# A change to a kernel

A Trainium2 kernel in raw Bass. Each change is traced through the code before it is run; then its result is given, and at the end why.

## The inputs

From the reference program:

~~~python
kernel_name = 'mk_lm_tower_d1_tok_ids1024_r4_7cb979'
~~~

The reference program's inputs, by name, type and shape:

~~~text
x: int32 [32, 128]
L0_tok_level_emb: float32 [32, 256]
L0_attn_w_in: float32 [512, 256]
L0_attn_b_in: float32 [512]
L0_attn_w_dt: float32 [256, 256]
L0_attn_b_dt: float32 [256]
L0_attn_A_log: float32 [256, 16]
L0_attn_w_B: float32 [16, 256]
L0_attn_b_B: float32 [16]
L0_attn_w_C: float32 [16, 256]
L0_attn_b_C: float32 [16]
L0_attn_D: float32 [256]
L0_attn_w_out: float32 [256, 256]
L0_attn_b_out: float32 [256]
L0_attn_gamma: float32 [256]
L0_attn_beta: float32 [256]
L0_ffn_router_w: float32 [8, 256]
L0_ffn_w1: float32 [8, 256, 1024]
L0_ffn_w2: float32 [8, 1024, 256]
~~~

## The kernel

This version passes the check below. Parts that the changes do not touch are left out, as marked.

~~~python
import concourse.bass as bass
from concourse import mybir
from contextlib import ExitStack
BATCH, SEQ = 32, 128
NTOK = BATCH * SEQ
LEVELS = 32
HID = 256
STATE = 16
FFN = 1024
EXPERTS = 8
TOPK = 2
CAP = max(1, int(1.25 * NTOK / EXPERTS * TOPK))
TOK_SCALE = 0.15
EPS = 1e-5
P = 128
GCH = P // STATE
GROUPS = HID // GCH
CHUNK = 512
NCHUNK = NTOK // CHUNK
TILES = CHUNK // P
COPIES = 3 * LEVELS
TT = 256
REGION = TOPK * CAP
DUMMY_ROW = EXPERTS * REGION
FTILES = (TOPK * NTOK + EXPERTS * (TT - 1)) // TT
NROWS = DUMMY_ROW + TT
XW = HID + EXPERTS + 1
INIT_PARTS = 9
DROP = 1.0e6
X_UP = 16.0
W_UP = 64.0
H_UP = 16.0
def channel_order():
    order = []
    for half in range(2):
        for row in range(P):
            strip, block, e = row // 32, (row % 32) // GCH, row % GCH
            order.append(half * P + (4 * block + strip) * GCH + e)
    return order
def program(nc, x_tok, level_emb, w_inT, b_in, w_dtT, b_dt, a_log, w_BT, b_B, w_CT, b_C, d_skip,
# ... lines 41 to 44 left out
    with ctx:
# ... lines 46 to 54 left out
        weights = sb("weights", [P, EXPERTS * 4 * WSEC], f16)
        W1H, W1L, W2H, W2L = range(4)
        def wsec(e, which, at, n):
            return weights[:, bass.ds((e * 4 + which) * WSEC + at, n)]
# ... lines 59 to 63 left out
        QN, QG = T_N // QUARTERS, GROUPS // QUARTERS
# ... lines 65 to 68 left out
        arena_n = 17472 - FFN - CHUNK
        arena = sb("arena", [P, arena_n])
        used = [0, 0]
        def part(phase, n, dt=f32):
            words = n if dt in (f32, i32) else n // 2
            at = used[phase]
            used[phase] += words
            assert used[phase] <= arena_n
            a = arena[:, at:at + words]
            return a if dt == f32 else a.bitcast(dt)
        TA, TB, TC = 0, T_N, 2 * T_N
        TDX, TZ, TRB, THB = [TC + P + k * HID for k in range(4)]
        NTAB = 2 * T_N + P + 4 * HID
        SMALL, SMALL_1 = NTAB - TC, TZ - TC
        table = part(0, NTAB, bf16)[0:COPIES, :]
        onehot = part(0, NTOK, bf16)[0:COPIES, :]
        HRING, ARING = 16, 4
        h_ring = [part(0, HRING // 2 * CHUNK), weights[:, (EXPERTS - 1) * 4 * WSEC:].bitcast(f32)]
        a_all = part(0, ARING * CHUNK)
        c_sb = part(0, CHUNK)
        z_sb = part(0, CHUNK)
# ... lines 90 to 95 stand in the diff
        x_T = [part(1, 2 * 2 * TT, f16).rearrange("p (l c t) -> p l c t", l=2, c=2) for _ in range(FR)]
        h_hi = [part(1, EXPERTS * TT, f16).rearrange("p (j t) -> p j t", j=8) for _ in range(FR)]
        h_lo = [part(1, EXPERTS * TT, f16).rearrange("p (j t) -> p j t", j=8) for _ in range(FR)]
        g_sb = [part(1, 2 * TT) for _ in range(4)]
        y_sb = [part(1, 2 * HID).rearrange("p (s n) -> p s n", s=2) for _ in range(FR)]
        def hslot(q):
            half, k = divmod(q % HRING, HRING // 2)
            return h_ring[half][:, k * CHUNK:(k + 1) * CHUNK]
        def aslot(q):
            return a_all[:, (q % ARING) * CHUNK:(q % ARING + 1) * CHUNK]
        rows4 = sb("rows4", [P, TILES, HID])
        x2T = v_sb[:, CHUNK:].rearrange("p (j c t) -> p j c t", j=2, c=2)
        payload = sb("payload", [P, TILES, XW])
        x_hi = payload[:, :, 0:HID].bitcast(f16)[:, :, 0:HID]
        x_lo = payload[:, :, 0:HID].bitcast(f16)[:, :, HID:2 * HID]
        bn6 = sb("bn6", [P, TILES, 6])
        mv = sb("mv", [P, TILES, 2])
        nrm = sb("nrm", [P, 4, TILES])
# ... lines 114 to 121 left out
        rw = sb("rw", [P, 2, EXPERTS])
        segmask = sb("segmask", [P, TILES * EXPERTS])
        row_base = sb("row_base", [P, EXPERTS])
# ... lines 125 to 130 left out
        def tmp(parts, *dims):
# ... lines 132 to 134 left out
            at = pro_at[0]
            pro_at[0] += n
            assert pro_at[0] <= 2 * WSEC
            return pro[0:parts, at:at + n]
# ... lines 139 to 162 left out
        NE = EXPERTS
# ... lines 164 to 166 left out
        cs = sb("cs", [P, TILES * NE])
        top = sb("top", [P, 3, TILES])
        hot = sb("hot", [P, TILES, 2, NE], bf16)
        dif = sb("dif", [P, TILES, NE])
        seen = sb("seen", [P, TILES + 1, 2 * NE])
        counts = sb("counts", [P, 2, TILES * 2 * NE])
        pos = sb("pos", [P, TILES, 2, NE])
        kept = sb("kept", [P, TILES, 2, NE])
        slot = sb("slot", [P, TILES, NE])
        mul1 = sb("mul1", [P, TILES, 2, NE])
        mul2 = sb("mul2", [P, TILES, 2, NE])
        red1 = sb("red1", [P, TILES, 2])
        red2 = sb("red2", [P, TILES, 2])
# ... lines 180 to 186 stand in the diff
        stage_at = [0]
        def row(n):
            at = stage_at[0]
            stage_at[0] += n
            assert stage_at[0] <= 2 * PIECE
            return stage[0:1, at:at + n]
        le = row(FT * NE).rearrange("p (i e) -> p i e", e=NE)
        le2 = row(FT * NE).rearrange("p (i e) -> p i e", e=NE)
        gt = row(NE * NT10).rearrange("p (e k) -> p e k", e=NE)
        cnt, n8, nt, ntc = row(2 * NE), row(NE), row(NE), row(NE)
        ex, bel, rw1, rw2 = row(FT), row(FT), row(FT), row(FT)
        tile_expert = sb("tile_expert", [1, FT], i32)
        tile_row = sb("tile_row", [1, FT], i32)
        tile_count = sb("tile_count", [1, 1], i32)
# ... lines 201 to 206 stand in the diff
        xbank, bbank = bank[0:2], bank[2:4] + [misc]
        ybank = ps("ybank", [P, CHUNK])
        pre = ps("pre", [P, TILES * HID])
        logit_ps = pre[:, 0:TILES * NE].rearrange("p (j e) -> p j e", e=NE)
        cnt_ps = pre[:, 64:192].rearrange("p (k f) -> p k f", k=2)
        xTp16 = misc[:, :].bitcast(f16).rearrange("p (l c t) -> p l c t", l=2, c=2)
        yb = [ybank, pre[:, 0:CHUNK], pre[:, CHUNK:2 * CHUNK]]
        ld_tok, ld_emb, ld_w, ld_p, ld_a, ld_d, ld_g = [sem(f"ld_{k}") for k in ("tok", "emb", "w", "p", "a", "d", "g")]
        consts = sem("consts")
        consts2 = sem("consts2")
        rows_init = sem("rows_init")
        vstep = sem("vstep")
        lev_out, lev_back = sem("lev_out"), sem("lev_back")
# ... lines 220 to 227 left out
        mul_v, mul_p, sum_done, v_done = sem("mul_v"), sem("mul_p"), sem("sum_done"), sem("v_done")
        pre_ready, hb_ready, var1, std1, t1_ready, h_ready = [
            sem(k) for k in ("pre_ready", "hb_ready", "var1", "std1", "t1_ready", "h_ready")]
        var2, std2, nrm2, x2_ready, hi_ready, xT_ready, xT_copied, logit_ready = [
            sem(k) for k in ("var2", "std2", "nrm2", "x2_ready", "hi_ready", "xT_ready", "xT_copied", "logit_ready")]
        hot_ready, cnt_ready, cnt_taken, route_done, scattered, h_stored = [
            sem(k) for k in ("hot_ready", "cnt_ready", "cnt_taken", "route_done", "scattered", "h_stored")]
        w_loaded = [sem("w_loaded0"), sem("w_loaded1")]
        w_hi, w_lo = sem("w_hi"), sem("w_lo")
        tiles_ready, scan_phase_over = sem("tiles_ready"), sem("scan_phase_over")
        f_in = [sem(f"f_in{k}") for k in range(FR)]
        f_tp, f_xT, f_h, f_g, f_hi, f_lo, f_y, f_tg, f_gate, f_meta, f_ys, f_out = [
            sem(f"f_{k}") for k in ("tp", "xT", "h", "g", "hi", "lo", "y", "tg", "gate", "meta", "ys", "out")]
        XPER = GROUPS + 4
# ... lines 242 to 248 stand in the diff
        S_GATE, S_STATS1, S_GAMMA, S_H = (21, 5), (10, 11, 12, 12), 13, 17
        S_STATS2, S_NORM2, S_LOW, S_CHOOSE, S_PLACE = 19, 22, 27, 30, 36
        A_STD1, A_STD2, A_NORM2, A_HIGH, A_TURNED = 16, 23, 25, 27, (28, 30)
        T_PROJECT, T_BASE, T_TURN, T_LOGITS, T_COUNT = (7, 9, 10, 11), 17, (27, 29), (29, 31), 36
        P_SEND = 11
        T_SUM = 8
        def piece_slot(k):
            return 2 + 3 * k
        def wait(eng, s, n):
            if not isinstance(n, int) or n > 0:
                eng.wait_ge(s, n)
        def chunks(eng, body):
            body(0, True, False, False)
            body(1, True, True, False)
            with eng.Fori(2, NCHUNK) as c:
# ... lines 264 to 281 stand in the diff
        @block.sync
        def _(sp_):
            dma = sp_.dma_start
            dma(x_int, x_tok).then_inc(ld_tok, 16)
            for k in range(3):
                dma(emb[k * LEVELS:(k + 1) * LEVELS, :], level_emb).then_inc(ld_emb, 16)
            for k in range(2):
                half = slice(k * HID, (k + 1) * HID)
                dma(pro_w[:, :, half], w_inT[:, half].rearrange("(c p) n -> p c n", p=P)).then_inc(ld_w, 16)
            dma(bin_b, b_in.partition_broadcast(COPIES)).then_inc(ld_w, 16)
            dma(pro_p[:, :, 0:HID], w_dtT.rearrange("(c p) n -> p c n", p=P)).then_inc(ld_p, 16)
            dma(pro_p[:, :, HID:HID + STATE], w_BT.rearrange("(c p) n -> p c n", p=P)).then_inc(ld_p, 16)
            dma(pro_p[:, :, HID + STATE:NP], w_CT.rearrange("(c p) n -> p c n", p=P)).then_inc(ld_p, 16)
# ... lines 295 to 301 left out
            sp_.wait_ge(p_hot, 1)
# ... lines 303 to 306 left out
            sp_.wait_ge(lev_out, 16)
            dma(lev_all, level_dram.rearrange("b t -> (b t)").partition_broadcast(COPIES)).then_inc(lev_back, 16)
            sp_.wait_ge(consts2, 1)
            blk = NROWS // TT // INIT_PARTS
            for k in range(INIT_PARTS):
                view = rows_dram[k * blk * TT:(k + 1) * blk * TT, :].rearrange("(t s p) w -> s p t w", p=P, s=2)
                for s in range(2):
                    dma(view[s], init_row[:, s:s + 1, :].to_broadcast([P, blk, XW])).then_inc(rows_init, 16)
            dma(out[NTOK:NTOK + TT, :].rearrange("(s p) n -> p s n", p=P), init_row[:, :, 0:HID]).then_inc(rows_init, 16)
            def load_piece(c, k):
                wait(sp_, w_lo, PIECES * c + k - 1)
                dst = stage[:, (k % 2) * PIECE:(k % 2 + 1) * PIECE]
                if k < 4:
                    src = w1[bass.ds(c, 1), (k // 2) * P:(k // 2 + 1) * P, (k % 2) * PIECE:(k % 2 + 1) * PIECE]
                    dma(dst, src.rearrange("e p n -> p (e n)")).then_inc(w_loaded[k % 2], 16)
                else:
                    src = w2[bass.ds(c, 1), (k - 4) * 2 * P:(k - 3) * 2 * P, :].rearrange("e (j p) n -> p (e j) n", p=P)
                    dma(dst.rearrange("p (j n) -> p j n", j=2), src).then_inc(w_loaded[k % 2], 16)
            def store_h(cp):
                sp_.wait_ge(h_ready, TILES * cp + TILES)
                dma(out[bass.ds(cp * CHUNK, CHUNK), :].rearrange("(j p) n -> p j n", p=P), rows4[:, :, :]).then_inc(h_stored, 16)
            def body(c, main, prev, prev2):
# ... lines 329 to 342 stand in the diff
                    sp_.wait_ge(f_meta, i - FR + 1)
                row = sp_.value_load(tile_row[0:1, bass.ds(i, 1)], min_val=0, max_val=DUMMY_ROW)
# ... lines 345 to 351 stand in the diff
            n = [0]
            def link(ins):
                ins.then_inc(consts, 1)
                n[0] += 1
                pool.wait_ge(consts, n[0])
            def diag(t, last=False):
                link(g.memset(t[:, :], 0.0))
                link(g.affine_select(out=t[:, :], in_=t[:, :], compare_op=ALU.not_equal, fill=1.0, base=0,
                                     pattern=[[-1, P]], channel_multiplier=1))
            for k in range(3):
                link(g.iota(lvl_id[k * LEVELS:(k + 1) * LEVELS, :], pattern=[[0, 1]], base=0, channel_multiplier=1,
                            allow_small_or_imprecise_dtypes=True))
                link(g.memset(not_first[k * LEVELS:(k + 1) * LEVELS, :], 0.0 if k == 0 else -1.0))
# ... lines 365 to 380 left out
            link(g.iota(tok_f[:, :], pattern=[[P, TILES]], base=-CHUNK, channel_multiplier=1,
# ... lines 382 to 384 left out
            link(g.iota(thr[:, :], pattern=[[TT, NT10]], base=0, channel_multiplier=0,
                        allow_small_or_imprecise_dtypes=True))
            link(g.iota(tile_no[:, :], pattern=[[1, FT]], base=0, channel_multiplier=0,
# ... lines 388 to 390 left out
            link(g.iota(init_row[:, :, XW - 1:XW].bitcast(i32), pattern=[[P, 2], [0, 1]], base=NTOK, channel_multiplier=1))
            pool.drain().then_inc(consts2, 1)
# ... lines 393 to 414 left out
            last_row, last_sum = pool.to_reg(DUMMY_ROW - 1), pool.to_reg(NTOK + TT - 1)
# ... lines 416 to 418 left out
            def mul(c, q):
                pool.wait_ge(scan_done, GROUPS * c + q + 1)
                if q == POOL_MULS[0]:
                    pool.wait_ge(x_copied, XPER * c + C_POS + 2)
                g.tensor_tensor(hslot(q), hslot(q), c_sb, ALU.mult).then_inc(mul_p, 1)
            def send(cp, j, k):
                if j == 0 and k == 0:
                    pool.wait_ge(route_done, cp + 1)
                    pool.reg_add(rows_sent, rows_sent, 16 * TOPK * TILES)
                    pool.wait_ge(rows_init, 16 * (2 * INIT_PARTS + 1))
                g.indirect_dma_start(
                    out=rows_dram, out_offset=bass.IndirectOffsetOnAxis(slot_i[:, j, k:k + 1], 0),
                    in_=payload[:, j, :], in_offset=None, bounds_check=last_row,
                    oob_is_err=False).then_inc(scattered, 16)
            def body(c, main, prev, prev2):
                pairs = [(j, k) for j in range(TILES) for k in range(TOPK)]
                for q in POOL_MULS:
                    if main:
                        mul(c, q)
# ... lines 438 to 444 stand in the diff
                pool.wait_ge(f_meta, i + 1)
                if not isinstance(i, int) or i > 0:
                    pool.wait_ge(f_out, sums_sent)
                pool.reg_add(sums_sent, sums_sent, 32)
                pool.wait_ge(h_stored, 16 * NCHUNK)
                for k in range(2):
                    g.indirect_dma_start(
                        out=out, out_offset=bass.IndirectOffsetOnAxis(tok_i[s][:, k:k + 1], 0),
                        in_=y_sb[s][:, k, :], in_offset=None, compute_op=ALU.add,
                        bounds_check=last_sum, oob_is_err=True).then_inc(f_out, 16)
            pool.wait_ge(tiles_ready, 1)
            tile_steps(pool, step)
# ... lines 457 to 459 left out
        def _(act):
            A = nc.scalar.activation
            act.wait_ge(p_var, 1)
            A(nrm[0:COPIES, 1, 0:1], nrm[0:COPIES, 0, 0:1], ACT.Sqrt).then_inc(p_std, 1)
            act.wait_ge(ld_a, 16)
            A(expA, expA, ACT.Exp).then_inc(p_eA, 1)
            act.wait_ge(p_abs, 1)
            A(sp[1], sp[0], ACT.Exp, scale=-1.0).then_inc(p_exp, 1)
            act.wait_ge(p_zc, 1)
            A(sp[8], sp[8], ACT.Exp).then_inc(p_ez, 1)
            def high(t, k, val, hi):
                act.wait_ge(split_val[t], k + 1)
                wait(act, table_ready[t], k)
                A(hi, val, ACT.Copy).then_inc(split_hi[t], 1)
            def middle(t, k, val, hi):
                act.wait_ge(split_rest[t], k + 1)
                A(hi, val, ACT.Copy).then_inc(split_mid[t], 1)
            def decay_quarter(k):
                act.wait_ge(p_arg, k + 1)
                A(a_val[k % 2], a_val[k % 2], ACT.Exp, scale=-1.0).then_inc(split_val["a"], 1)
# ... lines 480 to 503 left out
            def copy_decay(c, q):
                act.wait_ge(x_ready, XPER * c + xpos(q) + 1)
                wait(act, scan_done, GROUPS * c + q - (ARING - 1))
                dst = aslot(q).rearrange("p (b t) -> p b t", t=SEQ)[:, :, 1:]
                src = xbank[xpos(q) % 2][:, :].rearrange("p (b t) -> p b t", t=SEQ)[:, :, 1:]
                A(dst, src, ACT.Copy).then_inc(x_copied, 1)
            def copy_c(c):
                wait(act, mul_v, len(VEC_MULS) * c)
                wait(act, mul_p, len(POOL_MULS) * c)
                for k in range(2):
                    act.wait_ge(x_ready, XPER * c + C_POS + k + 1)
                    A(c_sb[:, k * TT:(k + 1) * TT], xbank[(C_POS + k) % 2][:, 0:TT], ACT.Copy).then_inc(x_copied, 1)
            def copy_z(c, half):
                act.wait_ge(x_ready, XPER * c + Z_POS[half] + 1)
# ... lines 518 to 525 stand in the diff
            def end_op(cp, q):
                if q == A_STD1:
                    act.wait_ge(var1, cp + 1)
                    A(nrm[:, 1, :], nrm[:, 0, :], ACT.Sqrt).then_inc(std1, 1)
                if q == A_STD2:
                    act.wait_ge(var2, cp + 1)
                    A(nrm[:, 1, :], nrm[:, 0, :], ACT.Sqrt).then_inc(std2, 1)
                if q == A_NORM2:
                    act.wait_ge(nrm2, cp + 1)
                    act.wait_ge(h_stored, 16 * (cp + 1))
                if q in (A_NORM2, A_NORM2 + 1):
                    for j in range(2 * (q - A_NORM2), 2 * (q - A_NORM2) + 2):
                        A(rows4[:, j, :], rows4[:, j, :], ACT.Identity, bias=nrm[:, 3, j:j + 1],
                          scale=nrm[:, 2, j:j + 1]).then_inc(x2_ready, 1)
                if q == A_HIGH:
                    act.wait_ge(x2_ready, TILES * cp + TILES)
                    wait(act, scattered, 16 * 2 * TILES * cp)
                    A(x_hi, rows4[:, :, :], ACT.Copy, scale=X_UP).then_inc(hi_ready, 1)
                for k in range(2):
                    if q == A_TURNED[k]:
                        act.wait_ge(xT_ready, 2 * cp + k + 1)
                        wait(act, logit_ready, 2 * cp + k)
                        A(x2T, pre[:, k * CHUNK:(k + 1) * CHUNK].rearrange("p (j c t) -> p j c t", j=2, c=2),
                          ACT.Copy).then_inc(xT_copied, 1)
            def body(c, main, prev, prev2):
                for q in range(GROUPS):
                    if main:
                        copy_decay(c, q)
                        if q == 3:
                            copy_c(c)
                        if q == 17:
                            copy_z(c, 0)
                        if q == 31:
# ... lines 559 to 572 stand in the diff
                wait(act, f_gate, i - FR + 1)
                A(tgate[s][:, :].unsqueeze(2), x_in[s][:, :, bass.ds(HID + e, 1)], ACT.Tanh, scale=0.5).then_inc(f_tg, 1)
                act.wait_ge(f_tp, i + 1)
                wait(act, f_h, 4 * (i - FR + 1))
                A(x_T[s], xTp16, ACT.Copy).then_inc(f_xT, 1)
            def activate(i, s):
                for b in range(4):
                    act.wait_ge(f_h, 4 * i + b + 1)
                    wait(act, f_lo, 4 * (i - 1) + b + 1)
                    A(g_sb[b], bank[b][:, :], ACT.Gelu, scale=1.0 / (X_UP * W_UP)).then_inc(f_g, 1)
                    act.wait_ge(f_g, 4 * i + b + 1)
                    if b == 0:
                        wait(act, f_y, i - FR + 1)
                    A(h_hi[s][:, 2 * b:2 * b + 2, :], g_sb[b].rearrange("p (j t) -> p j t", j=2), ACT.Copy,
                      scale=H_UP).then_inc(f_hi, 1)
            act.wait_ge(tiles_ready, 1)
            take_x(0, 0, 0)
            activate(0, 0)
            take_x(1, 1, 0)
            def step(m, u):
                i1, s1, _ = ahead(m, u, 1)
# ... lines 594 to 600 stand in the diff
            n = [0]
            base = [0]
            def done(ins):
                ins.then_inc(vstep, 1)
                n[0] += 1
            def after():
                dve.wait_ge(vstep, base[0] + n[0])
            def link(ins):
                done(ins)
                after()
            dve.wait_ge(ld_emb, 48)
            link(v.tensor_scalar(h0[:, :], emb[:, :], TOK_SCALE, None, ALU.mult))
            link(v.bn_stats(bn6[0:COPIES, 0, :], h0[:, :]))
            link(v.bn_aggr(mv[0:COPIES, 0, :], bn6[0:COPIES, 0, :]))
            v.tensor_scalar(nrm[0:COPIES, 0, 0:1], mv[0:COPIES, 0, 1:2], EPS, None, ALU.add).then_inc(p_var, 1)
# ... lines 616 to 618 left out
            link(v.reciprocal(nrm[0:COPIES, 2, 0:1], nrm[0:COPIES, 1, 0:1]))
            v.tensor_scalar(x0[:, :], h0[:, :], mv[0:COPIES, 0, 0:1], nrm[0:COPIES, 2, 0:1], ALU.subtract, ALU.mult).then_inc(p_x0, 1)
# ... lines 621 to 682 left out
            def table_op(q):
# ... lines 684 to 710 left out
                if q == 25:
                    v.tensor_scalar(onehot[:, CHUNK:], lev_all[:, CHUNK:], lvl_id[:, :], None, ALU.is_equal).then_inc(onehot_ready, 1)
# ... lines 713 to 723 left out
            v.tensor_scalar(onehot[:, 0:CHUNK], lev_all[:, 0:CHUNK], lvl_id[:, :], None, ALU.is_equal).then_inc(onehot_ready, 1)
# ... lines 725 to 728 left out
            def scan(c, q):
                dve.wait_ge(x_copied, XPER * c + xpos(q) + 1)
                dve.wait_ge(b_ready, GROUPS * c + q + 1)
                if q % 4 == 0:
                    wait(dve, sum_done, 8 * c + q // 4 - HRING // 4 + 1)
                v.tensor_tensor_scan(hslot(q), aslot(q), bbank[q % 3][:, :], 0.0, ALU.mult, ALU.add).then_inc(scan_done, 1)
            def mul(c, q):
                dve.wait_ge(scan_done, GROUPS * c + q + 1)
                dve.wait_ge(x_copied, XPER * c + C_POS + 2)
                v.tensor_tensor(hslot(q), hslot(q), c_sb, ALU.mult).then_inc(mul_v, 1)
            def gate_z(c, half):
                dve.wait_ge(sum_done, 8 * c + 4 * half + 4)
                dve.wait_ge(x_copied, XPER * c + Z_POS[half] + 1)
                wait(dve, pre_ready, 4 * c)
                v.tensor_tensor(v_sb[:, half * CHUNK:(half + 1) * CHUNK], ybank[:, :],
                                z_sb, ALU.mult).then_inc(v_done, 1)
            def weight_lo(c, k):
                dve.wait_ge(w_hi, PIECES * c + k + 1)
                hi, lo, at = (W1H, W1L, k * PIECE) if k < 4 else (W2H, W2L, (k - 4) * PIECE)
                v.scalar_tensor_tensor(wsec(c, lo, at, PIECE), stage[:, (k % 2) * PIECE:(k % 2 + 1) * PIECE], W_UP,
                                       wsec(c, hi, at, PIECE), ALU.mult, ALU.subtract).then_inc(w_lo, 1)
# ... lines 750 to 756 left out
            def variance(ready):
                after()
                v.tensor_scalar(nrm[:, 0, :], mv[:, :, 1], EPS, None, ALU.add).then_inc(ready, 1)
            def end_op(cp, q):
# ... lines 761 to 775 left out
                if q == S_H - 1:
                    dve.wait_ge(std1, cp + 1)
                    done(v.reciprocal(nrm[:, 2, :], nrm[:, 1, :]))
                if q in (S_H, S_H + 1):
# ... lines 780 to 783 left out
                    for j in range(2 * (q - S_H), 2 * (q - S_H) + 2):
                        v.scalar_tensor_tensor(rows4[:, j, :], rows4[:, j, :], nrm[:, 2, j:j + 1],
# ... lines 786 to 794 left out
                if q == S_NORM2:
                    dve.wait_ge(std2, cp + 1)
                    done(v.reciprocal(nrm[:, 2, :], nrm[:, 1, :]))
                if q == S_NORM2 + 1:
                    after()
                    v.scalar_tensor_tensor(nrm[:, 3, :], mv[:, :, 0], -1.0, nrm[:, 2, :], ALU.mult,
# ... lines 801 to 816 left out
            def choose(cp, i):
# ... lines 818 to 836 left out
                elif i == 11:
                    done(v.tensor_tensor(payload[:, :, HID:HID + NE], dif[:, :, :],
                                         top[:, 2, :].unsqueeze(2).to_broadcast([P, TILES, NE]), ALU.mult))
                    done(v.tensor_scalar(tok_f[:, :], tok_f[:, :], float(CHUNK), None, ALU.add))
# ... lines 841 to 843 left out
            def place(cp, i):
# ... lines 845 to 857 left out
                elif i == 6:
                    done(v.tensor_copy(seen[:, 0, :], seen[:, TILES, :]))
                    done(v.tensor_scalar(kept[:, :, :, :].rearrange(flat), pos[:, :, :, :].rearrange(flat), float(CAP), None, ALU.min))
# ... lines 861 to 865 left out
                elif i == 8:
                    done(v.tensor_tensor(slot[:, :, :], slot[:, :, :], row_base[:, :].unsqueeze(1).to_broadcast([P, TILES, NE]), ALU.add))
                    done(v.tensor_scalar(drop[:, :, :], red2[:, :, :], float(CAP), DROP, ALU.is_gt, ALU.mult))
# ... lines 869 to 880 left out
                i = 2 * (q - S_PLACE) + odd
                if 0 <= i < PLACE_STEPS:
                    place(cp, i)
            def body(c, main, prev, prev2):
                for q in range(GROUPS):
                    if main:
                        scan(c, q)
                    if prev:
                        routing(c - 1, q, 0)
                    if prev2:
                        routing(c - 2, q + GROUPS, 0)
                    if prev and q == 0:
# ... lines 893 to 899 stand in the diff
                        if not prev:
# ... lines 901 to 907 stand in the diff
                        end_op(c - 1, q)
                        routing(c - 1, q, 1)
                    if prev2:
                        routing(c - 2, q + GROUPS, 1)
            LN_STEPS, CHOOSE_COUNT, PLACE_COUNT = TILES + (1 + TILES) + 1, 14, 15
            PER_BODY = 2 * LN_STEPS + CHOOSE_COUNT + PLACE_COUNT
            body(0, True, False, False)
            body(1, True, True, False)
            before = n[0]
            with dve.Fori(2, NCHUNK) as c:
                base[0] = (c - 2) * PER_BODY + before
                n[0] = 0
                body(c, True, True, True)
                assert n[0] == PER_BODY, n[0]
            n[0] = before + PER_BODY * (NCHUNK - 2)
            base[0] = 0
            body(NCHUNK, False, True, True)
            body(NCHUNK + 1, False, False, True)
            link(v.tensor_scalar(cnt[:, :], seen[0:1, TILES, :], float(CAP), None, ALU.min))
            link(v.tensor_tensor(n8[:, :], cnt[:, 0:NE], cnt[:, NE:2 * NE], ALU.add))
            link(v.tensor_tensor(gt[:, :, :], n8[:, :].unsqueeze(2).to_broadcast([1, NE, NT10]),
                                 thr[:, :].unsqueeze(1).to_broadcast([1, NE, NT10]), ALU.is_gt))
            link(v.tensor_reduce(nt[:, :], gt[:, :, :], AX.X, ALU.add))
            link(v.tensor_tensor_scan(ntc[:, :], one8[:, :], nt[:, :], 0.0, ALU.mult, ALU.add))
            link(v.tensor_tensor(le[:, :, :], tile_no[:, :].unsqueeze(2).to_broadcast([1, FT, NE]), ntc[:, :].unsqueeze(1).to_broadcast([1, FT, NE]), ALU.is_ge))
            link(v.tensor_tensor(le2[:, :, :], le[:, :, :], nt[:, :].unsqueeze(1).to_broadcast([1, FT, NE]), ALU.mult))
            link(v.tensor_reduce(ex[:, :], le[:, :, :], AX.X, ALU.add))
            link(v.tensor_reduce(bel[:, :], le2[:, :, :], AX.X, ALU.add))
            link(v.tensor_tensor(rw1[:, :], tile_no[:, :], bel[:, :], ALU.subtract))
            link(v.tensor_scalar(rw2[:, :], ex[:, :], float(REGION), None, ALU.mult))
            link(v.scalar_tensor_tensor(bel[:, :], rw1[:, :], float(TT), rw2[:, :], ALU.mult, ALU.add))
            link(v.tensor_scalar(tile_row[:, :], bel[:, :], float(DUMMY_ROW), None, ALU.min))
# ... lines 940 to 946 stand in the diff
                    if b == 0:
                        wait(dve, f_y, i - FR + 1)
                    pair = "p (j t) -> p j t"
                    v.scalar_tensor_tensor(h_lo[s][:, 2 * b:2 * b + 2, :], g_sb[b].rearrange(pair, j=2), H_UP,
                                           h_hi[s][:, 2 * b:2 * b + 2, :], ALU.mult, ALU.subtract).then_inc(f_lo, 1)
            def meta(i, s, m):
                back = 0.5 / (H_UP * W_UP)
                dve.wait_ge(f_tg, i + 1)
                wait(dve, f_ys, i - FR + 1)
                v.tensor_scalar(gate[s][:, :], tgate[s][:, :], back, back, ALU.mult, ALU.add).then_inc(f_gate, 1)
                dve.wait_ge(f_in[s], 16 * (m + 1))
                wait(dve, f_out, 32 * (i - FR + 1))
                v.tensor_copy(tok_i[s][:, :].unsqueeze(2), x_in[s][:, :, XW - 1:XW].bitcast(i32)).then_inc(f_meta, 1)
            def evacuate(i, s):
                dve.wait_ge(f_y, i + 1)
                dve.wait_ge(f_gate, i + 1)
                wait(dve, f_out, 32 * (i - FR + 1))
                last = None
                for k in range(2):
                    last = v.tensor_scalar(y_sb[s][:, k, :], yb[s][:, k * HID:(k + 1) * HID], gate[s][:, k:k + 1], None, ALU.mult)
                last.then_inc(f_ys, 1)
            meta(0, 0, 0)
            low_half(0, 0)
            meta(1, 1, 0)
            def step(m, u):
                i, s, _ = ahead(m, u, 0)
                i1, s1, _ = ahead(m, u, 1)
                i2, s2, m2 = ahead(m, u, 2)
# ... lines 975 to 981 stand in the diff
            pe.wait_ge(consts2, 1)
            pe.wait_ge(p_x0, 1)
            for k in range(2):
                last = nc.tensor.transpose(misc[:, k * COPIES:(k + 1) * COPIES], x0[:, k * P:(k + 1) * P], ident[0:COPIES, 0:COPIES])
            last.then_inc(p_x0T, 1)
            pe.wait_ge(p_x0Ts, 1)
            pe.wait_ge(ld_w, 48)
            for k in range(2):
                last = mm(ybank[0:COPIES, 0:HID], rowsT[:, k, :], pro_w[:, k, 0:HID], start=(k == 0), stop=(k == 1))
            last.then_inc(p_xs, 1)
            for k in range(2):
                last = mm(zbank[0:COPIES, 0:HID], rowsT[:, k, :], pro_w[:, k, HID:], start=(k == 0), stop=(k == 1))
# ... lines 994 to 1003 left out
            def c0(c):
                return isinstance(c, int) and c == 0
            def hot_cols(c, at, n):
                return onehot[:, bass.ds(c * CHUNK + at, n)]
            def expand(c, pos_, lhsT, at=0, n=CHUNK):
                wait(pe, x_copied, XPER * c + pos_ - 1)
                mm(xbank[pos_ % 2][:, 0:n], lhsT, hot_cols(c, at, n), start=True, stop=True).then_inc(x_ready, 1)
            def expand_decay(c, q):
# ... lines 1012 to 1018 left out
                if q == 3:
                    for k in range(2):
                        expand(c, C_POS + k, table[:, TC:TC + P], k * TT, TT)
# ... lines 1022 to 1025 left out
            def expand_input(c, q):
                if c0(c) and q % QG == 0:
                    pe.wait_ge(table_ready["b"], q // QG + 1)
                wait(pe, scan_done, GROUPS * c + (q - 2 if q > 2 else (-1, 0, -2)[q]))
                mm(bbank[q % 3][:, :], table[:, TB + q * P:TB + (q + 1) * P], hot_cols(c, 0, CHUNK),
                   start=True, stop=True).then_inc(b_ready, 1)
            def sum_states(c, b):
                half, blk = b // 4, b % 4
                if blk == 0:
                    wait(pe, v_done, 2 * c + half)
                    mm(ybank[:, :], table[:, TDX + half * P:TDX + (half + 1) * P], hot_cols(c, 0, CHUNK), start=True, stop=False)
                q1 = 4 * b + 4
                pe.wait_ge(mul_v, len(VEC_MULS) * c + muls_before(VEC_MULS, q1))
# ... lines 1039 to 1041 left out
                last.then_inc(sum_done, 1)
            def project_out(cp, j):
# ... lines 1044 to 1047 left out
                for half in range(2):
                    at = half * CHUNK + j * P
                    mm(o, v_sb[:, at:at + P], wo[:, half, :], start=(half == 0), stop=False)
# ... lines 1051 to 1056 left out
            def turn_x2(cp, part_):
                pe.wait_ge(x2_ready, TILES * cp + 2 * part_ + 2)
                for j in (2 * part_, 2 * part_ + 1):
                    for k in range(2):
                        at = j * HID + k * P
                        last = nc.tensor.transpose(pre[:, at:at + P], rows4[:, j, k * P:(k + 1) * P], ident[:, :])
# ... lines 1063 to 1074 left out
            def body(c, main, prev, prev2):
                if main and not prev2:
                    pe.wait_ge(onehot_ready, c + 1)
                if prev and not prev2:
                    pe.wait_ge(ld_g, 48)
                for q in range(GROUPS):
                    if main:
                        for k in ((0, 1) if q == 0 else (q + 1,)):
                            if k < GROUPS:
# ... lines 1084 to 1087 left out
                    if prev:
                        if q < T_SUM and q % 4 == 0:
                            sum_states(c - 1, (q + GROUPS - T_SUM) // 4)
                        for j in range(TILES):
                            if q == T_PROJECT[j]:
                                project_out(c - 1, j)
                        if q == T_BASE:
                            row_base_terms(c - 1)
                        for k in range(2):
                            if q == T_TURN[k]:
                                turn_x2(c - 1, k)
                            if q == T_LOGITS[k]:
                                logits(c - 1, k)
                    if prev2 and q + GROUPS == T_COUNT:
# ... lines 1102 to 1110 stand in the diff
                pe.wait_ge(f_in[s], 16 * (m + 1))
                wait(pe, f_xT, i)
                for k in range(2):
                    halves = x_in[s][:, k, 0:HID].bitcast(f16)
                    for l in range(2):
                        for c in range(2):
                            last = nc.tensor.transpose(xTp16[:, l, c, k * P:(k + 1) * P],
                                                       halves[:, l * HID + c * P:l * HID + (c + 1) * P], ident16[:, :])
                last.then_inc(f_tp, 1)
            def first_product(i, s):
                e = expert_of(i)
                pe.wait_ge(f_xT, i + 1)
                for j in range(8):
# ... lines 1124 to 1126 left out
                    o = bank[b][:, (j % 2) * TT:(j % 2 + 1) * TT]
                    for c in range(2):
                        at = c * FFN + j * P
                        wh, wl = wsec(e, W1H, at, P), wsec(e, W1L, at, P)
# ... lines 1131 to 1135 left out
            def second_product(i, s):
                e = expert_of(i)
                pe.wait_ge(f_lo, 4 * i + 4)
                wait(pe, f_ys, i - FR + 1)
                for k in range(2):
                    o = yb[s][:, k * HID:(k + 1) * HID]
                    for j in range(8):
                        hh, hl = h_hi[s][:, j, k * P:(k + 1) * P], h_lo[s][:, j, k * P:(k + 1) * P]
                        wh, wl = wsec(e, W2H, j * HID, HID), wsec(e, W2L, j * HID, HID)
                        mm(o, hh, wh, start=(j == 0), stop=False)
                        mm(o, hh, wl, start=False, stop=False)
                        last = mm(o, hl, wh, start=False, stop=(j == 7))
                last.then_inc(f_y, 1)
            turn_rows(0, 0, 0)
            first_product(0, 0)
            turn_rows(1, 1, 0)
            def step(m, u):
# ... lines 1153 to 1158 stand in the diff
            tile_steps(pe, step)
def kernel(**inputs):
    import numpy as np
    import concourse.bacc as bacc
    from concourse.bass_utils import run_bass_kernel_spmd
    order = np.array(channel_order())
    a = {k: np.asarray(v) for k, v in inputs.items()}
    z_rows = HID + order
    w_in = np.concatenate([a["L0_attn_w_in"][:HID], a["L0_attn_w_in"][z_rows]], axis=0)
    b_in = np.concatenate([a["L0_attn_b_in"][:HID], a["L0_attn_b_in"][z_rows]], axis=0)
    laid = {
        "x_tok": a["x"], "level_emb": a["L0_tok_level_emb"], "w_inT": w_in.T, "b_in": b_in,
        "w_dtT": a["L0_attn_w_dt"].T, "b_dt": a["L0_attn_b_dt"], "a_log": a["L0_attn_A_log"],
# ... lines 1172 to 1182 left out
    out = nc.dram_tensor("out_0", (NTOK + TT, HID), mybir.dt.float32, kind="ExternalOutput").ap()
    program(nc, *args, out)
    r = run_bass_kernel_spmd(nc, [arrays], core_ids=[0])
    return r.results[0]["out_0"][:NTOK].reshape(BATCH, SEQ, HID)
~~~

## The check

Each version is built for the chip and then run in the instruction-level simulator with its race detector on. The run must end, and the outputs must be finite and agree with the reference within bounds. A version can fail by a data race, a semaphore race, a deadlock, NaN or inf, wrong values, a read of memory that it has not written, or a refusal by the build. The simulator fills memory that was never written with NaN and refuses most reads of bytes that still belong to an earlier tile.

## Change 1, to the kernel above

~~~diff
--- before.py
+++ after.py
@@ -90,6 +90,7 @@
         v_sb = part(0, 2 * CHUNK)
         PIECE = FFN // 2
         PIECES = 8
+        stage_word = used[0]
         stage = part(0, 2 * PIECE)
         FR = 3
         x_in = [part(1, 2 * XW).rearrange("p (s w) -> p s w", s=2) for _ in range(FR)]
@@ -180,7 +181,7 @@
         drop = sb("drop", [P, TILES, 2])
         slot_i = sb("slot_i", [P, TILES, 2], i32)
         NT10 = REGION // TT
-        FT = FTILES + FR
+        FT = -(-FTILES // FR) * FR + FR
         thr = sb("thr", [1, NT10])
         tile_no = sb("tile_no", [1, FT])
         one8 = sb("one8", [1, NE])
@@ -201,6 +202,7 @@
         tgate = [part(1, 2) for k in range(FR)]
         gate = [part(1, 2) for k in range(FR)]
         tok_i = [part(1, 2, i32) for k in range(FR)]
+        assert used[1] <= stage_word
         bank = [ps(f"bank{k}", [P, CHUNK]) for k in range(4)]
         zbank = bank[0]
         misc = ps("misc", [P, CHUNK])
@@ -242,7 +244,7 @@
         def xpos(q):
             return q if q < 4 else (q + 2 if q < 18 else q + 3)
         C_POS, Z_POS = 4, (20, 35)
-        VEC_MULS = [q for q in range(GROUPS) if q % 4 == 3 and q not in (19,)]
+        VEC_MULS = [q for q in range(7, GROUPS, 4)]
         POOL_MULS = [q for q in range(GROUPS) if q not in VEC_MULS]
         def muls_before(group_list, q):
             return sum(1 for k in group_list if k < q)
@@ -264,18 +266,21 @@
                 body(c, True, True, True)
             body(NCHUNK, False, True, True)
             body(NCHUNK + 1, False, False, True)
-        def tile_steps(eng, step, ahead_=0):
-            count = eng.value_load(tile_count[0:1, 0:1], min_val=1, max_val=FTILES)
-            def guarded(m, u):
-                with eng.If(count > FR * m + u + ahead_):
-                    step(m, u)
-                eng.end_ifs()
-            step(0, 0)
-            for u in range(1, FR):
-                guarded(0, u)
-            with eng.Fori(1, FTILES // FR) as m:
+        LEAST_TILES = TOPK * (CAP // TT)
+        assert NTOK >= CAP and LEAST_TILES > FR
+        def tile_steps(eng, step, before_rounds=None, ahead_=0):
+            count = eng.value_load(tile_count[0:1, 0:1], min_val=LEAST_TILES, max_val=FTILES)
+            for u in range(FR):
+                step(0, u)
+            if before_rounds:
+                before_rounds()
+            with eng.Fori(1, -(-FTILES // FR)) as m:
                 for u in range(FR):
-                    guarded(m, u)
+                    with eng.If(count > FR * m + u + ahead_):
+                        step(m, u)
+                    eng.end_ifs()
+        EARLY = CAP // TT
+        assert EARLY > FR + 1
         def ahead(m, u, k):
             return FR * (m + (u + k) // FR) + (u + k) % FR, (u + k) % FR, m + (u + k) // FR
         block = ctx.enter_context(nc.Block())
@@ -329,14 +334,16 @@
                 for q in range(GROUPS):
                     if prev:
                         for k in range(PIECES):
-                            if q == max(piece_slot(k - 2), 0):
+                            if main and q == max(piece_slot(k - 2), 0):
                                 load_piece(c - 1, k)
                         if q == S_H + 1:
                             store_h(c - 1)
             chunks(sp_, body)
+            for k in range(2):
+                load_piece(EXPERTS - 1, k)
             sp_.wait_ge(scattered, 16 * 2 * TILES * NCHUNK)
             sp_.wait_ge(tiles_ready, 1)
-            sp_.wait_ge(scan_phase_over, 4)
+            sp_.wait_ge(scan_phase_over, 3)
             def load_x(i, s, first):
                 if not first:
                     sp_.wait_ge(f_tp, i - FR + 1)
@@ -345,7 +352,12 @@
                 dma(x_in[s], rows_dram[bass.ds(row, TT), :].rearrange("(s p) w -> p s w", p=P)).then_inc(f_in[s], 16)
             for i in range(FR):
                 load_x(i, i, True)
-            tile_steps(sp_, lambda m, u: load_x(FR * (m + 1) + u, u, False), 1)
+            def step(m, u):
+                load_x(FR * (m + 1) + u, u, False)
+                if isinstance(m, int):
+                    for k in (2 * u + 2, 2 * u + 3):
+                        load_piece(EXPERTS - 1, k)
+            tile_steps(sp_, step, ahead_=1)
         @block.gpsimd
         def _(pool):
             g = nc.gpsimd
@@ -438,7 +450,6 @@
                     if prev2 and q >= P_SEND and pairs:
                         send(c - 2, *pairs.pop(0))
             chunks(pool, body)
-            pool.drain().then_inc(scan_phase_over, 1)
             def step(m, u):
                 i, s, _ = ahead(m, u, 0)
                 pool.wait_ge(f_ys, i + 1)
@@ -518,8 +529,6 @@
                 wait(act, v_done, 2 * c + half - 1)
                 A(z_sb, xbank[Z_POS[half] % 2][:, :], ACT.Copy).then_inc(x_copied, 1)
             def weight_hi(c, k):
-                if isinstance(c, int) and c == NCHUNK - 1 and k == 0:
-                    act.wait_ge(sum_done, 8 * NCHUNK)
                 act.wait_ge(w_loaded[k % 2], 16 * (PIECES // 2 * c + k // 2 + 1))
                 which, at = (W1H, k * PIECE) if k < 4 else (W2H, (k - 4) * PIECE)
                 A(wsec(c, which, at, PIECE), stage[:, (k % 2) * PIECE:(k % 2 + 1) * PIECE], ACT.Copy, scale=W_UP).then_inc(w_hi, 1)
@@ -559,14 +568,16 @@
                             copy_z(c, 1)
                         if not prev:
                             table_op(q)
-                    if prev:
+                    if prev and main:
                         for k in range(PIECES):
                             if q == piece_slot(k):
                                 weight_hi(c - 1, k)
+                    if prev:
                         end_op(c - 1, q)
             chunks(act, body)
             act.drain().then_inc(scan_phase_over, 1)
-            act.wait_ge(scan_phase_over, 4)
+            A(nrm[:, 1, :], nrm[:, 0, :], ACT.Gelu)
+            act.wait_ge(scan_phase_over, 3)
             def take_x(i, s, m):
                 act.wait_ge(f_in[s], 16 * (m + 1))
                 e = act.value_load(tile_expert[0:1, bass.ds(i, 1)], min_val=0, max_val=NE - 1)
@@ -594,7 +605,13 @@
                 i2, s2, m2 = ahead(m, u, 2)
                 activate(i1, s1)
                 take_x(i2, s2, m2)
-            tile_steps(act, step)
+                if isinstance(m, int):
+                    for k in (2 * u, 2 * u + 1):
+                        weight_hi(EXPERTS - 1, k)
+            def rest_of_weights():
+                for k in range(2 * FR, PIECES):
+                    weight_hi(EXPERTS - 1, k)
+            tile_steps(act, step, rest_of_weights)
         @block.vector
         def _(dve):
             v = nc.vector
@@ -893,7 +910,7 @@
                         mul(c - 1, VEC_MULS[-1])
                     if main:
                         for k in VEC_MULS:
-                            if q == max(k, 4) + 1:
+                            if q == k + 1:
                                 mul(c, k)
                         if q == S_GATE[0]:
                             gate_z(c, 0)
@@ -901,7 +918,7 @@
                             table_op(q)
                     if prev:
                         for k in range(PIECES):
-                            if q == piece_slot(k):
+                            if main and q == piece_slot(k):
                                 weight_lo(c - 1, k)
                         if q == S_GATE[1]:
                             gate_z(c - 1, 1)
@@ -940,7 +957,7 @@
             link(v.tensor_copy(tile_count[:, :], ntc[:, NE - 1:NE]))
             v.tensor_scalar(tile_expert[:, :], ex[:, :], float(NE - 1), None, ALU.min).then_inc(tiles_ready, 1)
             dve.drain().then_inc(scan_phase_over, 1)
-            dve.wait_ge(scan_phase_over, 4)
+            dve.wait_ge(scan_phase_over, 3)
             def low_half(i, s):
                 for b in range(4):
                     dve.wait_ge(f_hi, 4 * i + b + 1)
@@ -975,7 +992,13 @@
                 low_half(i1, s1)
                 evacuate(i, s)
                 meta(i2, s2, m2)
-            tile_steps(dve, step)
+                if isinstance(m, int):
+                    for k in (2 * u, 2 * u + 1):
+                        weight_lo(EXPERTS - 1, k)
+            def rest_of_weights():
+                for k in range(2 * FR, PIECES):
+                    weight_lo(EXPERTS - 1, k)
+            tile_steps(dve, step, rest_of_weights)
         @block.tensor
         def _(pe):
             mm = nc.tensor.matmul
@@ -1102,9 +1125,9 @@
                         count_pairs(c - 2)
             chunks(pe, body)
             pe.drain().then_inc(scan_phase_over, 1)
-            pe.wait_ge(scan_phase_over, 4)
+            pe.wait_ge(scan_phase_over, 3)
             pe.wait_ge(tiles_ready, 1)
-            pe.wait_ge(w_lo, PIECES * NCHUNK)
+            pe.wait_ge(w_lo, PIECES * (EXPERTS - 1))
             def expert_of(i):
                 return pe.value_load(tile_expert[0:1, bass.ds(i, 1)], min_val=0, max_val=NE - 1)
             def turn_rows(i, s, m):
@@ -1153,6 +1176,8 @@
                 i, s, _ = ahead(m, u, 0)
                 i1, s1, _ = ahead(m, u, 1)
                 i2, s2, m2 = ahead(m, u, 2)
+                if not isinstance(m, int):
+                    pe.wait_ge(w_lo, PIECES * EXPERTS)
                 first_product(i1, s1)
                 turn_rows(i2, s2, m2)
                 second_product(i, s)
~~~

### Trace

1. The diff in order, with no judgement.
- `stage_word = used[0]` records the arena offset of `stage`.
- `FT` becomes `-(-FTILES // FR) * FR + FR`; it sizes `tile_no`, `le`, `le2`, `ex` and others.
- `assert used[1] <= stage_word` is new.
- `VEC_MULS` becomes 7, 11, ..., 31; `POOL_MULS` is its complement.
- `tile_steps` runs three unguarded steps, then an optional callback, then the guarded loop. `LEAST_TILES` and `EARLY` are new.
- Sync: no `load_piece` when `main` is false; pieces 0 and 1 of expert 7 are loaded after `chunks`; pieces 2 to 7 inside `step(0, u)`; `scan_phase_over` is waited to 3.
- Pool: its drain and increment of `scan_phase_over` are gone.
- Scalar: the `sum_done` wait in `weight_hi` goes, `weight_hi` of expert 7 moves to the tile phase, and a Gelu on `nrm` is added.
- Vector: `mul` placement changes and `weight_lo` of expert 7 moves to the tile phase.
- Tensor: waits for `w_lo` 56 first and for 64 from `m` = 1 on.

2. Constants. `CAP` = 1280, `REGION` = 2560, `DUMMY_ROW` = 20480, `FTILES` = (8192 + 2040) // 256 = 39. `FT` was 42 and is 13 * 3 + 3 = 42. The loop bound 39 // 3 = 13 equals the new ceiling 13. `LEAST_TILES` = 10 and `EARLY` = 5, so both asserts hold (10 > 3 and 5 > 4).

3. Does the overlay assert hold? `TB = T_N` and the slice `TB + q * P` suggest `T_N` = 4096, whose definition is left out. With it, `NTAB` = 9344 bf16 = 4672 words. Phase 0 before `stage` is 4672 + 2048 + 4096 + 2048 + 512 + 512 + 1024 = 14912 words; with `stage` it is 15936, exactly `arena_n`. Phase 1 is 1590 + 1536 + 3072 + 3072 + 2048 + 1536 + 18 = 12872 words. The assert holds, and tile-phase buffers do not touch `stage`.

4. Can the count be below 10, making unguarded steps wrong? Each of the two choices keeps at least min(4096, 1280) = 1280 pairs even if all tokens choose one expert, so at least 2560 rows, hence 10 tiles. The first three steps, and `load_x` up to tile 5, are always real. Closed.

5. Can tensor work use expert 7 before its weights exist? Before the wait for 64, it runs `first_product` on tiles 0 to 3 and `second_product` on 0 to 2. Each token has one choice outside expert 7, so those experts hold at least 1280 kept rows, or 5 tiles. At `m` = 1, `u` = 0, `i1` = 4 comes after `pe.wait_ge(w_lo, PIECES * EXPERTS)`. Bodies 1 to 7 give 7 * 8 = 56 increments, which meets the initial wait. Closed.

6. Does the moved pipeline deadlock? `load_piece(7, k)` waits for `w_lo` 56 + k - 1. Pieces 0 and 1 need 55 and 56, reached already. Pieces 2 and 3 need 57 and 58, given by Vector `step(0, 0)` with k = 0, 1. Pieces 4 and 5 need 59 and 60 from `step(0, 1)`; 6 and 7 need 61 and 62, where 62 comes from k = 5 in `step(0, 2)`. The callback does 6 and 7 and reaches 64. Scalar does the matching `weight_hi` in each step, with `w_loaded` thresholds 16 * (28 + k // 2 + 1). No cycle appears.

7. Is the removed Pool drain covered? Pool multiplies in `h_ring` and raises `mul_p`. `sum_states` visibly waits for `mul_v`; its lines 1039 to 1041, where the `mul_p` wait would stand, are left out. If that wait stands there, the Tensor drain follows it and supplies the order. The remaining drains number three: Scalar, Vector, Tensor. The count matches, and nothing printed shows a fault.

8. The `mul` move. Old Vector set: 3, 7, 11, 15, 23, 27, 31; new: 7, 11, 15, 19, 23, 27, 31, still seven. Index 31 is done at q = 0 of the next body by `mul(c - 1, VEC_MULS[-1])`. The others run at `q == k + 1`, from q = 8, after their `scan`. Pool takes 3. Closed.

9. The new Gelu reads `nrm[:, 0, :]` and writes `nrm[:, 1, :]`. Scalar has waited `var2` and `nrm2` for the last chunk. Vector's reciprocal of `nrm[:, 1, :]` comes before the `nrm2` operation, which waits by `after()`. Nothing printed reads row 1 later. Closed.

10. Who else uses `stage`? The helper is `return stage[0:1, at:at + n]`. It yields `le` at 0:336, `le2` at 336:672, `gt` at 672:752, `cnt`, `n8`, `nt`, `ntc` at 752:792, and `ex`, `bel`, `rw1`, `rw2` at 792:960. All are partition 0 of the bytes that `load_piece` fills: k = 0 writes `stage[:, 0:512]` and k = 1 writes `stage[:, 512:1024]`.

11. Is the early load ordered against that scratch? Sync leaves `chunks` once `store_h(7)` has met `h_ready` 32, which Vector raises near q = 17 and 18 of body 8. It then issues `load_piece(EXPERTS - 1, 0)` and `(…, 1)`, waiting only for `w_lo` 55 and 56, met in body 7. The waits on `scattered` and `tiles_ready` come after these two loads. So Vector's scratch writes do not precede the loads by any semaphore.

12. Does Vector wait for the loads before its scratch? After `body(NCHUNK + 1, ...)` it runs `link(v.tensor_scalar(cnt[:, :], ...))` through `link(v.tensor_copy(tile_count...))`, waiting only on its own `vstep`. The load's completion goes to `w_loaded`, whose printed waiter is Scalar's `weight_hi`. For expert 7 that runs in `step(0, 0)`, after `tiles_ready`, which Vector raises at the end of the scratch. So there is no path from load completion to scratch. Formerly `weight_lo(7, 7)` sat in Vector body 8 ahead of the scratch, and its chain through `w_hi` covered every load.

13. Effects. The write of `cnt` at 752:768 and the second DMA's write of 512:1024 are unordered, and so are `le` and the first DMA. The Trainium skill states that data has landed only once the full completion count has been seen; Vector does not see it before the scratch. If the DMA lands first, Vector overwrites 960 words of partition 0, and `weight_hi(7, 0)` and `(7, 1)` turn routing counts into weights of expert 7. If it lands in the middle, tile numbers are damaged instead. No schedule is clean: the loaded row must survive until the tile phase, while the scratch is always written in between or mixed with it.

14. Weighing. The certain fault is the pair of early loads into `stage` against the tile-table scratch in the same bytes. It is an unordered write against write, met by the race detector before any output can be compared; wrong expert 7 weights would follow if it were not reported. The other changed places close, or rest on left-out lines without a visible fault. The forecast is a data race on `stage`.

Verdict before the run: it fails with a data race (chance of passing: 4 in 100).

### Result

The version failed with a data race.

~~~text
RaceCondition: Single-core race (core 0)
WRITE(arena) without proper synchronization with prior op WRITE(arena) that updates w_loaded1 to 464, but this WRITE only waited on w_loaded1 >= 448. The prior op is SDMA packets on HWDGE queue of SP (qSPDynamicHW) engines 0,1,2,3,4,5,6,7,8,9,10,11,12,13,14,15 (#106 on engine 0).
Prior Instruction I-194 :  SP DMACopy wait:S[w_lo]>=56 out=[dt.float32@arena_set+15424:[[15936, 128], [1, 512]]] in=[dt.float32@in_w1_set+1835520:[[1024, 128], [1, 512]]] queue=qSPDynamicHW mode=Copy oob_is_err=True cce_op=AluOpType.bypass single_packet=False ant_dge_precooked=True  update:S[w_loaded1]+=16
Current Instruction I-3264 : DVE TensorScalarPtr wait:S[route_done]>=8 out=[dt.float32@arena_set+15664:[[15936, 1], [1, 16]]] in=[dt.float32@seen_set+64:[[80, 1], [1, 16]], 1280] op0=AluOpType.min reverse0=False op1=AluOpType.bypass reverse1=False apply_transpose=False is_tensor_scalar_addr=False is_scalar_tensor_tensor=False is_tensor_tensor_scan=False negate_second_output=False  update:S[vstep]++1
~~~

## Trying a fix

Steps 10 to 13 found this. I-194 is `load_piece(EXPERTS - 1, 1)`, writing from arena word 15424 (14912 + 512); I-3264 writes `cnt` at 15664 (14912 + 752). Vector is only known to have waited for `w_loaded1` 448, not 464. Both early loads must follow `tiles_ready`.

~~~diff
--- before.py
+++ after.py
@@ -340,8 +340,8 @@
                             store_h(c - 1)
             chunks(sp_, body)
+            sp_.wait_ge(scattered, 16 * 2 * TILES * NCHUNK)
+            sp_.wait_ge(tiles_ready, 1)
             for k in range(2):
                 load_piece(EXPERTS - 1, k)
-            sp_.wait_ge(scattered, 16 * 2 * TILES * NCHUNK)
-            sp_.wait_ge(tiles_ready, 1)
             sp_.wait_ge(scan_phase_over, 3)
             def load_x(i, s, first):
~~~

`tiles_ready` rises when Vector's last scratch operation completes, and each earlier one was awaited through `vstep`, so both loads now follow every use of the scratch. Vector needs neither load before that point, so no cycle arises; thresholds 55 to 62 of `w_lo` stay reachable. The remaining risk is a hidden second fault: the dropped Pool drain rests on a `mul_p` wait that likely stands in left-out lines, and the moved weights of expert 7 have not yet run. Chance of passing: 86 in 100.

The patched version passed the check.

The pass confirms that both loads now follow the scratch, and no second fault showed with the Pool drain gone; the patched version was not run on a chip. The patch cures the fault. It gives up the overlap of these two loads with the end of routing. "Both early loads must follow `tiles_ready`" is too strong: scratch in bytes that the loads never touch would do too. The forecast's "likely" `mul_p` wait was a guess at left-out lines.

## Why change 1 failed

The deciding rule is a DMA rule of the Trainium skill: data has landed only once the full completion count arrives. In the first kernel `weight_lo(7, 7)` preceded the scratch on Vector, and its chain through `w_hi` covered all the loads.

By the code a chip could be harmed too (not run): either the scratch replaces loaded weights on partition 0 before `weight_hi` reads them, or a load damages tables still in use.

The trace in hindsight. The forecast was right, by the right cause; steps 10 to 12 decided it.

Step 12 is false in one phrase: the scratch operations from `cnt` on were said to run "waiting only on its own `vstep`". I-3264 waits for `route_done` >= 8. That wait orders no load, so the finding stands.

Step 13 is false where it says "No schedule is clean". Loads that land after the last read of the scratch leave both the tables and the weights intact, since `weight_hi` waits for `w_loaded`. In the failing version no semaphore enforced that order; the patched version enforces it and passes. For the same reason step 14 is false where it says that wrong expert 7 weights "would follow": they could follow, depending on when the loads land.

Step 3's total used an inferred `T_N`; the message's 15424, which is 14912 + 512, supports it. Step 7 leaned on left-out lines for the `mul_p` wait. The patched version passed with the Pool drain still gone, which agrees with that step but does not show the wait itself.

To carry over. When a load into a shared staging buffer is moved, or the consumer that ordered it is, list every other view of those bytes and check that each writer waits for the load's full completion count and for its readers, or that the load waits for that writer and its readers.
